# A change to a kernel

A Trainium2 kernel in raw Bass. Each change is traced through the code before it is run; then its result is given, and at the end why.

## The inputs

From the reference program:

~~~python
kernel_name = 'mk_gnn_resnorm_d2_gnn_r16_8ba629'
~~~

The reference program's inputs, by name, type and shape:

~~~text
x: float32 [6250, 64]
src: int32 [200000]
dst: int32 [200000]
edge_attr_16: float32 [200000, 16]
L0_gnn_W_l1: float32 [128, 64]
L0_gnn_b_l1: float32 [128]
L0_gnn_W_r1: float32 [128, 64]
L0_gnn_W_l2: float32 [64, 128]
L0_gnn_b_l2: float32 [64]
L0_gnn_W_r2: float32 [64, 128]
L1_gnn_W0: float32 [64, 144]
L1_gnn_b0: float32 [64]
L1_gnn_W1: float32 [64, 144]
L1_gnn_b1: float32 [64]
L1_gnn_W2: float32 [64, 144]
L1_gnn_b2: float32 [64]
L1_gnn_g0: float32 [64]
L1_gnn_be0: float32 [64]
L1_gnn_g1: float32 [64]
L1_gnn_be1: float32 [64]
~~~

## The kernel

This version passes the check below. Parts that the changes do not touch are left out, as marked.

~~~python
import math
from contextlib import ExitStack
import concourse.bass as bass
from concourse import mybir
N = 6250
E = 200000
NT = 49
NP = NT * 128
SW = 256
NST = 25
LASTW = NP - 24 * SW
TAIL = N - 48 * 128
# ... lines 13 to 22 left out
def bands(a, b):
    mu = [upto(d) - upto(a) for d in range(a, b + 1)]
    ns = max(1, math.ceil(most(mu[-1]) / 128))
    found = []
    for j in range(ns):
        met = [i for i in range(b - a) if most(mu[i + 1]) > 128 * j and mu[i] - Z * math.sqrt(mu[i]) < 128 * (j + 1)]
        if j == 0:
            met.append(0)
        if j == ns - 1:
            met.append(b - a - 1)
        found.append(((a + min(met)) // 4, (a + max(met)) // 4 - (a + min(met)) // 4 + 1))
    return found
def cut(a, b):
    best = {b: (0.0, [])}
    for x in range(b - 4, a - 4, -4):
        options = []
        for y in range(x + 4, b + 1, 4):
            w = bands(x, y)
            if max(q for _, q in w) <= 4:
                options.append((sum(150 + 26 * q for _, q in w) + best[y][0], [(x, y, w)] + best[y][1]))
        best[x] = min(options, key=lambda o: o[0])
    return best[a][1]
BANK = 32
WINDOWS = [w for a in range(0, NP, BANK) for w in cut(a, a + BANK)]
SLOT = [(x // 4, j, qa, width, j == 0, j == len(w) - 1) for x, y, w in WINDOWS for j, (qa, width) in enumerate(w)]
NS = len(SLOT)
TS = -(-NS // 128)
HS = 64
NH = -(-NS // HS)
# ... lines 52 to 74 stand in the diff
PD = 32
NPW = NP // PD
PJ = [max(1, math.ceil(most(upto(PD * (w + 1)) - upto(PD * w)) / 128)) for w in range(NPW)]
PSLOT = [(w, j) for w in range(NPW) for j in range(PJ[w])]
NPS = len(PSLOT)
CH = 32
NCH = -(-NPS // CH)
PT = -(-NPW // 128)
PIECES = []
for _c in range(NCH):
    _p = []
    for _i, (_w, _j) in enumerate(PSLOT[_c * CH:_c * CH + CH]):
        if _p and _p[-1][0] == _w:
            _p[-1][2] += 1
        else:
            _p.append([_w, _j, _j + 1, _i])
    PIECES.append(_p)
LANDED = [sum(16 * len(PIECES[c]) for c in range(i % 3, i + 1, 3)) for i in range(NCH)]
CHUNKS = [range(max(0, h - 1) * NCH // (NH - 1), h * NCH // (NH - 1)) for h in range(NH)]
f32, f16, f8, i32, i16, u8, u16 = (mybir.dt.float32, mybir.dt.float16, mybir.dt.float8e4, mybir.dt.int32,
                                   mybir.dt.int16, mybir.dt.uint8, mybir.dt.uint16)
ALU = mybir.AluOpType
ACT = mybir.ActivationFunctionType
AX = mybir.AxisListType
ROUNDS = [(2, (0, 2)), (2, (4, 6)), (2, (8, 10)), (2, (12,)), (3, (1, 3)), (3, (5, 7)), (3, (9, 11))]
CHECKED = [(p, b) for p, blocks in ROUNDS for b in blocks]
EARLY = 3584
FOLD = [(0, 13), (13, 25), (25, 37), (37, 49)]
# ... lines 103 to 106 left out
def spread(m, name, cnt, a, b):
    x = (m["ea_sum"][32, :] if name == "ea_sum" else m[name])[a:b]
    return x.rearrange("(p c) -> p c", p=16), cnt[:, 0:(b - a) // 16]
def scratch(x):
    return x[:].rearrange("p a b -> p (a b)").bitcast(f32).rearrange("p (a b) -> p a b", b=64)
def gnn(nc, ins, out):
    ctx = ExitStack()
    with ctx:
        def sb(name, shape, dt=f32):
            return ctx.enter_context(nc.sbuf_tensor(name, shape, dt))
        def sem(name):
            return ctx.enter_context(nc.semaphore(name))
        m = {
            "adj": nc.dram_tensor("adj", [NST, 128, NT * SW], f8, kind="Internal").ap(),
# ... lines 121 to 139 left out
            "gb": sb("gb", [64, 4]),
            "flag": sb("flag", [1, 2], i32),
            "Ares": sb("Ares", [128, RB, 2, NT * SW], f8),
            "s_st": [sem(f"s_st{i}") for i in range(2)],
            "s_eo": [sem(f"s_eo{i}") for i in range(2)],
            "s_res": [sem(f"s_res{i}") for i in range(RB)],
            "csum": sb("csum", [16, 2, 4]),
            "s_cl": sem("s_e_cl"),
            "s_cr": sem("s_e_cr"),
            "s_cd": sem("s_e_cd"),
        }
        build(nc, ins, m)
        layers(nc, ins, m, out)
def build(nc, ins, m):
    ctx = ExitStack()
    with ctx:
        def sb(name, shape, dt=f32):
            return ctx.enter_context(nc.sbuf_tensor(name, shape, dt))
        def ps(name, shape, dt=f32):
            return ctx.enter_context(nc.psum_tensor(name, shape, dt))
        def sem(name):
            return ctx.enter_context(nc.semaphore(name))
        taken = [0] * RB
        def within(i, shape, dt):
            size = math.prod(shape[1:]) * mybir.dt.size(dt)
            at = taken[i]
            taken[i] = at + -(-size // 32) * 32
            assert taken[i] <= 2 * NT * SW
# ... lines 168 to 174 stand in the diff
        off = within(0, [128, TS], f32)
        nb = within(0, [128, TS], f32)
        io = within(0, [128, 46, 16], i16)
        L = within(0, [128, TS + PT], f32)
        Lo = within(0, [128, TS + PT], f32)
        Li = within(0, [128, TS + PT], i32)
        c2 = within(0, [128, TS + PT], f32)
        sti = within(0, [128, TS], i32)
        jk = within(0, [128, RW], f16)
        G = within(0, [128, 4, RW], i32)
        rows = within(0, [128, 4, 128, 2], i32)
        nat = within(0, [128, 2, 2, 128], f32)
        vs = within(0, [128, 3, 2, 128], i16)
# ... lines 188 to 196 stand in the diff
        A = within(2, [128, 8, 128], u16)
        B = within(2, [128, 8, 128], u16)
        Bv = within(2, [128, 8, 128], u16)
        Bt = within(2, [128, 2, 128, 8], u16)
        ohd = within(2, [128, 4, PD, CH], f16)
        pb = within(2, [128, NPS], i16)
# ... lines 203 to 209 stand in the diff
        eax = sb("eax", [128, 2, CH, 16])
        ea_flat = sb("ea16", [128, 4, CH * 33 + 95], f16)
        ea16 = ea_flat[:, :, 0:CH * 33].rearrange("p g (k c) -> p g k c", c=33)
        PW = [ps(f"PW{i}", [128, 512]) for i in range(RING)]
        PT_ = ps("PT", [128, 2, 128])
        PA = [ps(f"PA{i}", [128, 512]) for i in range(2)]
        s_ends = sem("s_ends")
        s_con = sem("s_con")
        s_io = sem("s_io")
        s_id = sem("s_id")
        s_x = sem("s_x")
        s_w = sem("s_w")
        s_L = sem("s_L")
        s_G = [sem(f"s_G{i}") for i in range(4)]
        s_sti = sem("s_sti")
        s_rows = [sem(f"s_rows{i}") for i in range(4)]
        s_nat = sem("s_nat")
        s_tp = sem("s_tp")
        s_tab = sem("s_tab")
        s_dig = sem("s_dig")
        s_one = sem("s_one")
        s_own = sem("s_own")
        s_sm = sem("s_sm")
        s_tr = sem("s_tr")
        s_oh = sem("s_oh")
        s_pe = sem("s_pe")
        s_wev = sem("s_wev")
        s_un = sem("s_un")
        s_st, s_eo = m["s_st"], m["s_eo"]
        s_psd = sem("s_psd")
        s_str = sem("s_str")
        s_el = [sem(f"s_el{i}") for i in range(3)]
        s_ones = sem("s_ones")
        s_hi = sem("s_hi")
        s_lo = sem("s_lo")
        s_pp = sem("s_pp")
        s_eas = sem("s_eas")
        s_xh = sem("s_xh")
        s_xd = sem("s_xd")
        s_xl = sem("s_xl")
        SEQ = [0, 1, *range(TS, TS + PT), *range(2, TS)]
        NTH = {t: i for i, t in enumerate(SEQ)}
        stage_end = [max(LAST_OF[8 * st:8 * st + 8]) // HS for st in range(NST)]
        pa_end = [max(c for c in range(NCH) for p in PIECES[c] if p[0] // 8 == st) for st in range(NST)]
        def unpacked_after(h):
            return [st for st in range(NST) if (stage_end[st] == h - 1 if h < NH else stage_end[st] >= h - 1)]
# ... lines 256 to 262 stand in the diff
            sp.dma_start(ends[:], ins["ends"].broadcast_to([128, NR])).then_inc(s_ends, 16)
            sp.dma_start(ww[:], ins["c_ww"]).then_inc(s_ends, 16)
            sp.dma_start(off[:], ins["c_off"]).then_inc(s_ends, 16)
# ... lines 266 to 272 stand in the diff
                sp.dma_start(m[name][:], ins["c_" + name]).then_inc(s_w, 16)
            sp.dma_start(m["b2"][:], ins["c_b2"].broadcast_to([128, 64])).then_inc(s_w, 16)
            for i in range(3):
                sp.dma_start(m["ws"][i][:], ins[f"c_ws{i}"]).then_inc(s_w, 16)
                sp.dma_start(m["wc"][i][:], ins[f"c_wc{i}"]).then_inc(s_w, 16)
            sp.wait_ge(s_sti, NTH[TS + PT - 1] + 1)
            with nc.allow_non_contiguous_dma(reason="small table"):
                sp.dma_start(m["starts"].rearrange("(t p) -> p t", p=128), wsti[:]).then_inc(s_psd, 16)
            sp.wait_ge(s_psd, 16)
            sp.dma_start(startr[:], m["starts"][0:NPW].rearrange("(o a) -> o a", o=1)).then_inc(s_str, 16)
            sp.wait_ge(s_str, 16)
            at = {}
            for c in range(NCH):
                new = [w for w, _, _, _ in PIECES[c] if w not in at]
                if new:
                    _, values = nc.values_load_multi_w_load_instructions(
                        startr[0:1, new[0]:new[-1] + 1], engines=[mybir.EngineType.SP], min_val=0, max_val=E,
                        skip_runtime_bounds_check_because="a count of at most E edges")
                    at.update(zip(new, values))
                if c == NCH - 4:
                    for i in range(2):
                        sp.wait_ge(s_eo[i], 16 * (EARLY // SW // 2))
                    there, here = spread(m, "ea_sum", cnt, 0, EARLY)
                    sp.dma_start(here, there).then_inc(m["s_cl"], 16)
                if c >= 3:
                    sp.wait_ge(s_lo, c - 2)
                for w, j0, j1, i in PIECES[c]:
                    src = ins["erow"][bass.ds(at[w], 128 * PJ[w]), :].rearrange("(p j) f -> p j f", j=PJ[w])
                    sp.dma_start(eaf[:, c % 3, i:i + j1 - j0, :], src[:, j0:j1, :]).then_inc(s_el[c % 3], 16)
            sp.wait_ge(m["s_cr"], 4)
            there, here = spread(m, "rc_d", cnt, 0, EARLY)
            sp.dma_start(there, here).then_inc(m["s_cd"], 16)
            for b in range(RB - 1):
# ... lines 306 to 311 stand in the diff
                    sp.wait_ge(s_st[h], 16 * (b + 1))
                    sp.dma_start(m["Ares"][:, b, h, :], m["adj"][2 * b + h]).then_inc(m["s_res"][b], 16)
        @block.gpsimd
        def _(g):
            def first(t):
                i = NTH[t]
                g.wait_ge(s_L, i + 1)
                if i >= 4:
                    g.wait_ge(s_sti, i - 3)
                nc.gpsimd.indirect_dma_start(
                    out=G[:, i % 4, :], out_offset=None, in_=ins["dst"][0:NR * RW].rearrange("(a b) -> a b", b=RW),
                    in_offset=bass.IndirectOffsetOnAxis(ap=Li[:, t:t + 1], axis=0)).then_inc(s_G[i % 4], 16)
            def second(t):
                g.wait_ge(s_sti, NTH[t] + 1)
                if t >= 4:
                    g.wait_ge(s_nat, t - 3)
                nc.gpsimd.indirect_dma_start(
                    out=rows[:, t % 4].rearrange("p a b -> p (a b)"), out_offset=None, in_=ins["pairs"],
                    in_offset=bass.IndirectOffsetOnAxis(ap=sti[:, t:t + 1], axis=0)).then_inc(s_rows[t % 4], 16)
            def keep(st):
                n = NT * (SW if st < NST - 1 else LASTW)
                g.wait_ge(s_un, st + 1)
                g.dma_start(m["adj"][st, :, 0:n].bitcast(u8), stage[st % 2][:, 0:n // 2].bitcast(u8)).then_inc(s_st[st % 2], 16)
            nc.gpsimd.memset(ea_flat[:], 1.0).then_inc(s_ones, 1)
            for t in SEQ[0:4]:
                first(t)
            second(0)
            second(1)
            first(2)
# ... lines 341 to 344 left out
            for h in range(NH + 2):
# ... lines 346 to 349 left out
                for st in unpacked_after(h) if h <= NH else []:
                    keep(st)
                if h >= 1 and h <= NH:
# ... lines 353 to 357 left out
        def _(v):
# ... lines 359 to 365 left out
            def first(t):
# ... lines 367 to 369 left out
                if t < TS:
                    own(nc.vector.tensor_scalar(Lo[:, t:t + 1], L[:, t:t + 1], float(RW), off[:, t:t + 1], ALU.mult,
                                                ALU.add))
                else:
                    own(nc.vector.tensor_single_scalar(Lo[:, t:t + 1], L[:, t:t + 1], float(RW), ALU.mult))
            def second(t):
# ... lines 376 to 379 left out
                at = sti[:, t:t + 1] if t < TS else wsti[:, t - TS:t - TS + 1]
                nc.vector.tensor_tensor(at, Lo[:, t:t + 1], c2[:, t:t + 1], ALU.add).then_inc(s_sti, 1)
# ... lines 382 to 385 left out
                node, src, d = vs[:, t % 3, 0, :], vs[:, t % 3, 1, :], dig[:]
                op = nc.vector.tensor_scalar
                op(d[:, 0], src, 0x70, None, ALU.bitwise_and)
                op(d[:, 1], src, 0x0E, None, ALU.bitwise_and)
                op(d[:, 2], src, 0x1F00, None, ALU.bitwise_and)
                op(d[:, 3], node, -4, None, ALU.bitwise_and)
                op(d[:, 4], node, 4, 0x20, ALU.logical_shift_left, ALU.bitwise_and)
                op(d[:, 5], node, 6, 0x40, ALU.logical_shift_left, ALU.bitwise_and)
                op(d[:, 6], src, 3, 8, ALU.logical_shift_left, ALU.bitwise_and)
                op(d[:, 7], src, 4, 8, ALU.logical_shift_right, ALU.bitwise_and).then_inc(s_dig, 1)
                v.wait_ge(s_dig, 2 * t + 1)
                tt = nc.vector.tensor_tensor
                own(tt(d[:, 4:6], d[:, 4:6], base[:], ALU.bitwise_or))
                tt(d[:, 4:6], d[:, 4:6], d[:, 6:8], ALU.logical_shift_left).then_inc(s_dig, 1)
            def onehot(to, n, first_, table):
                shape = [128, n, 8, 16]
                return nc.vector.tensor_tensor(
                    to.rearrange("p v (g s) -> p v g s", s=16),
                    io[:, first_:first_ + n, :].rearrange("p v (o s) -> p v o s", o=1).broadcast_to(shape),
                    table.rearrange("p (o g s) -> p o g s", o=1, s=16).broadcast_to(shape), ALU.is_equal)
            def valued(to, of, n, table):
                return nc.vector.tensor_tensor(
                    to, of, table.bitcast(u16).rearrange("p (o s) -> p o s", o=1).broadcast_to([128, n, 128]), ALU.mult)
            def small(t):
                v.wait_ge(s_dig, 2 * t + 2)
                if t:
                    v.wait_ge(s_tr, t)
                d, w = dig[:], wide(t)
# ... lines 414 to 428 stand in the diff
                    v.wait_ge(s_pe, HS * (h - 1))
                if h % 2 == 0:
                    v.wait_ge(s_tr, t + 1)
                    v.wait_ge(s_sm, t + 1)
                shape = [128, HS, 8, 4, 2]
                nc.vector.tensor_tensor(
                    lo[:, h % 2].rearrange("p s (i j e) -> p s i j e", i=8, e=2),
# ... lines 436 to 444 stand in the diff
                v.wait_ge(s_wev, min(NBK, 8 * st + 8))
                if st >= 2:
                    v.wait_ge(s_st[st % 2], 16 * (st // 2))
                if st == 0:
                    v.wait_ge(s_xl, 1)
                of = packed[:, st % 4, 0:NT * n // 4].rearrange("p (h a q) -> p a h q", h=NT, a=2)
                to = stage[st % 2][:, 0:NT * n // 2].rearrange("p (h z a q) -> p z a h q", h=NT, z=2, a=2)
                nc.vector.tensor_scalar(to[:, 0], of, 0x0F0F, None, ALU.bitwise_and)
                nc.vector.tensor_scalar(to[:, 1], of, 4, 0x0F0F, ALU.logical_shift_right,
                                        ALU.bitwise_and).then_inc(s_un, 1)
            def attributes(c):
                n = min(CH, NPS - c * CH)
                r = c % 4
                v.wait_ge(s_el[c % 3], LANDED[c])
                if c >= 4:
# ... lines 460 to 468 stand in the diff
            nc.vector.memset(base[:, 0], 0x40)
            nc.vector.memset(base[:, 1], 0x08)
            v.wait_ge(s_ends, 48)
            for t in SEQ[0:4]:
                first(t)
            first(2)
            second(0)
            second(1)
            for t in range(TS, TS + PT):
                second(t)
            first(3)
            v.wait_ge(s_io, 48)
            digits(0)
            small(0)
            second(2)
            first(4)
            digits(1)
            second(3)
            for h in range(NH):
                t = h // 2
                large(h)
                if h == 0:
                    v.wait_ge(s_xh, 1)
                    nc.vector.tensor_tensor(scratch(m["Xop"][1]), m["R"][:], m["Xop"][0][:, :, 0:64],
                                            ALU.subtract).then_inc(s_xd, 1)
                for c in CHUNKS[h]:
                    attributes(c)
                if h % 2 == 0 and t + 1 < TS:
                    small(t + 1)
                if h % 2 and t + 2 < TS:
                    digits(t + 2)
                if h % 2 and t + 5 < TS:
                    first(t + 5)
                if h % 2 and t + 4 < TS:
                    second(t + 4)
                for st in unpacked_after(h):
                    unpack(st)
                if h == NH - 1:
                    v.wait_ge(m["s_cl"], 16)
                    counts(nc, v, cnt[:], m["csum"][:, 0, :], m["s_cr"])
            for st in unpacked_after(NH):
                unpack(st)
            v.wait_ge(s_w, 16 * 15)
            nc.vector.tensor_scalar(m["wl1"][:], m["wl1"][:], m["scl"][:, 0:1], None, ALU.mult)
            for i in range(3):
                nc.vector.tensor_scalar(m["ws"][i][:], m["ws"][i][:], m["scl"][:, 0:1], None, ALU.mult)
                nc.vector.tensor_scalar(m["wc"][i][:], m["wc"][i][:], m["scl"][0:97, 1:2], None, ALU.mult)
        @block.tensor
        def _(pe):
            def turn(t):
                pe.wait_ge(s_nat, t + 1)
                if t >= 1:
                    pe.wait_ge(s_tab, t)
# ... lines 522 to 527 stand in the diff
            turn(2)
            begun = -1
            for h in range(NH):
                if h % 2 == 0 and h // 2 + 3 < TS:
                    turn(h // 2 + 3)
                pe.wait_ge(s_oh, h + 1)
                for k in range(h * HS, min(NS, h * HS + HS)):
                    _, _, qa, w, start, stop = SLOT[k]
                    bank = qa // 8
                    if bank > begun:
# ... lines 538 to 555 stand in the diff
                    pe.wait_ge(s_lo, c + 1)
                    n = min(CH, NPS - c * CH)
                    for i in range(n):
                        w, j = PSLOT[c * CH + i]
                        st = w // 8
                        if j == 0 and w % 8 == 0 and st >= 2:
                            pe.wait_ge(s_eas, st - 1)
                        last = nc.tensor.matmul(PA[st % 2][:, w % 8 * PD:w % 8 * PD + PD],
                                                ea_flat[:, c % 4, i * 33:i * 33 + 128], ohd[:, c % 4, :, i],
                                                start=j == 0, stop=j == PJ[w] - 1)
                    last.then_inc(s_pp, 1)
        @block.scalar
        def _(act):
            def natural(t):
                act.wait_ge(s_rows[t % 4], 16 * (t // 4 + 1))
                if t >= 2:
                    act.wait_ge(s_tp, t - 1)
                nc.scalar.activation(nat[:, t % 2, 0, :], rows[:, t % 4, :, 0], ACT.Identity, bias=nb[:, t:t + 1])
                nc.scalar.copy(nat[:, t % 2, 1, :], rows[:, t % 4, :, 1]).then_inc(s_nat, 1)
            def table(t):
                act.wait_ge(s_tp, t + 1)
                if t >= 3:
                    act.wait_ge(s_dig, 2 * (t - 2) - 1)
                nc.scalar.copy(vs[:, t % 3], PT_[:]).then_inc(s_tab, 1)
            def across(t):
                act.wait_ge(s_sm, t + 1)
                if t >= 2:
                    act.wait_ge(s_oh, 2 * (t - 1))
                nc.scalar.copy(At[:, t % 2], A[:].rearrange("p i (s o) -> p s i o", o=1).broadcast_to([128, 128, 8, 2]))
                nc.scalar.copy(Bt[:, t % 2], Bv[:].rearrange("p j s -> p s j")).then_inc(s_tr, 1)
            def high(c):
                n = min(CH, NPS - c * CH)
# ... lines 588 to 595 left out
            def evacuate(b):
# ... lines 597 to 601 left out
                to = packed[:, st % 4, 0:NT * n].rearrange("p (h q) -> p h q", h=NT)[:, :, o:o + 8]
                nc.scalar.activation(to, PW[b % RING][:, 0:416].rearrange("p (q h) -> p h q", h=52)[:, 0:NT], ACT.Copy,
# ... lines 604 to 623 left out
            for h in range(NH + 1):
                if h < NH:
                    for c in CHUNKS[h]:
                        high(c)
                while g < NBK and LAST_OF[g] // HS <= h - 1:
# ... lines 629 to 641 left out
def counts(nc, v, cnt, total, s_cr):
    nc.vector.tensor_reduce(total, cnt.rearrange("p (c i) -> p i c", i=4), AX.X, ALU.add).then_inc(s_cr, 1)
    v.wait_ge(s_cr, 1)
    nc.vector.tensor_single_scalar(cnt, cnt, 1.0, ALU.max).then_inc(s_cr, 1)
    v.wait_ge(s_cr, 2)
    nc.vector.reciprocal(cnt, cnt).then_inc(s_cr, 1)
    v.wait_ge(s_cr, 3)
    nc.vector.tensor_single_scalar(cnt, cnt, 1 / CS, ALU.mult).then_inc(s_cr, 1)
def layers(nc, ins, m, out):
    ctx = ExitStack()
    with ctx:
        def sb(name, shape, dt=f32):
            return ctx.enter_context(nc.sbuf_tensor(name, shape, dt))
        def ps(name, shape, dt=f32):
            return ctx.enter_context(nc.psum_tensor(name, shape, dt))
        def sem(name):
            return ctx.enter_context(nc.semaphore(name))
        t = {
            "Ares": m["Ares"],
            "Aring": sb("Aring", [128, 2, 2, NT * SW], f8),
            "S": sb("S", [128, 2, 512]),
            "rc": sb("rc", [128, 2, 512]),
            "cnt": sb("cnt", [16, NP // 16]),
# ... lines 665 to 683 left out
            "s_ar": [[sem(f"s_ar{i}_{h}") for h in range(2)] for i in range(2)],
# ... lines 685 to 688 left out
            "s_cd": sem("s_cd"),
# ... lines 690 to 695 left out
        t["acc"] = t["hT"][:].rearrange("p a b -> p (a b)").bitcast(u16)[:, 0:13 * SW // 2]
        sets = [{}, {}, {}]
        def pick(k):
            def get(name):
                if name not in sets[k]:
                    sets[k][name] = sem(f"q{k}_{name}")
# ... lines 702 to 714 left out
        slow.append(Stage())
        setup(nc, ins, m, t, lambda: list(sets[2].values()), slow[-1])
        for p in range(5):
            slow.append(Stage())
            general(nc, ins, m, t, p, pick(2), slow[-1])
            slow.append(Stage())
            propagate(nc, ins, m, t, p, pick(p % 2), out,
                      lambda p=p: [*sets[2].values(), *sets[1 - p % 2].values()], slow[-1])
            if p in (2, 3):
                slow.append(Stage())
# ... lines 725 to 735 left out
        with nc.Block() as block:
            @block.sync
            def _(sp):
                wrong = sp.value_load(m["flag"][0:1, 0:1], min_val=0, max_val=1)
                with sp.If(wrong == 1):
                    for k, part in enumerate(slow):
# ... lines 742 to 744 left out
            def _(g):
                wrong = g.value_load(m["flag"][0:1, 0:1], min_val=0, max_val=1)
                with g.If(wrong == 1):
                    for k, part in enumerate(slow):
# ... lines 749 to 751 left out
            def _(v):
                wrong = v.value_load(m["flag"][0:1, 0:1], min_val=0, max_val=1)
                with v.If(wrong == 1):
                    for k, part in enumerate(slow):
# ... lines 756 to 758 left out
            def _(pe):
                wrong = pe.value_load(m["flag"][0:1, 0:1], min_val=0, max_val=1)
                with pe.If(wrong == 1):
                    for k, part in enumerate(slow):
# ... lines 763 to 765 left out
            def _(act):
                wrong = act.value_load(m["flag"][0:1, 0:1], min_val=0, max_val=1)
                with act.If(wrong == 1):
                    for k, part in enumerate(slow):
# ... lines 770 to 785 left out
def restart(nc, ins, m, t, used):
    clear, load = Stage(), Stage()
    @clear.gpsimd
    def _(g):
# ... lines 790 to 793 left out
    def _(sp):
        sp.dma_start(m["R"][:], ins["x"].rearrange("(t p) f -> p t f", p=128)).then_inc(t["s_again"], 16)
    @load.vector
    def _(v):
        v.wait_ge(t["s_again"], 16)
        nc.vector.tensor_tensor(m["R"][:], m["R"][:],
                                m["b2"][:].rearrange("p (o f) -> p o f", o=1).broadcast_to([128, NT, 64]), ALU.add)
    return clear, load
def general(nc, ins, m, t, p, sem, block):
# ... lines 803 to 825 left out
    def _(sp):
# ... lines 827 to 852 left out
    def _(g):
# ... lines 854 to 871 left out
    def _(v):
        if p >= 1:
            X = m["Xop"][p % 2]
            nc.vector.scalar_tensor_tensor(scratch(m["Xop"][(p + 1) % 2]), X[:, :, 64:128], 1 / LO,
                                           X[:, :, 0:64], ALU.mult, ALU.add).then_inc(s_y, 1)
# ... lines 877 to 880 left out
        for h, half in enumerate(halves):
# ... lines 882 to 884 left out
            with v.Fori(0, nch):
# ... lines 886 to 888 left out
                for b in half:
                    v.wait_ge(s_go, 1).then_inc(s_go, -1)
                    nc.vector.tensor_scalar(goh, gio, gf[:, 0:1], -512.0 * b, ALU.subtract,
                                            ALU.is_equal).then_inc(s_oh, 1)
# ... lines 893 to 898 left out
            for i, b in enumerate(half):
# ... lines 900 to 902 left out
                if p in (0, 1):
# ... lines 904 to 909 left out
                    nc.vector.tensor_tensor(goh[0:64, 0:n], flat[i][:, 0:n], w, ALU.mult).then_inc(s_k, 1)
# ... lines 911 to 921 left out
    def _(pe):
        pe.wait_ge(s_k, 1)
        for h, half in enumerate(halves):
            if h:
                pe.wait_ge(s_zz, 2)
            for i, b in enumerate(half):
                last = nc.tensor.matmul(flat[i], msg[:, 0:rows], goh, start=True, stop=False)
            last.then_inc(s_k2, 1)
            with pe.Fori(0, nch):
                for i, b in enumerate(half):
# ... lines 932 to 935 left out
            for i, b in enumerate(half):
                last = nc.tensor.matmul(flat[i], msg[:, 0:rows], goh, start=False, stop=True)
            last.then_inc(s_z, 1)
# ... lines 939 to 946 left out
def setup(nc, ins, m, t, past, block):
# ... lines 948 to 950 left out
    def _(g):
# ... lines 952 to 960 left out
    def _(sp):
# ... lines 962 to 964 left out
        there, here = spread(m, "ea_sum", t["cnt"], 0 if slow else EARLY, NP)
# ... lines 966 to 970 left out
    def _(pe):
        for i in range(3):
            last = nc.tensor.matmul(t["PB"][:, i:i + 1], m["wc"][i][64:97, :], m["scl"][64:97, 2:3], start=True,
                                    stop=True)
        last.then_inc(s_bp, 1)
    @block.scalar
    def _(act):
        act.wait_ge(s_bp, 1)
        nc.scalar.copy(t["bag"][:, 4:7], t["PB"][:, 0:3])
def multiply(nc, t, a, x, b, tiles):
    n = blk(b)
    for h in tiles:
# ... lines 983 to 988 left out
        last = nc.tensor.matmul(o, x[:, h, :], rhs, start=h == 0, stop=h == NT - 1)
    if h == NT - 1:
        last.then_inc(t["s_mm"], 1)
def propagate(nc, ins, m, t, p, sem, out, past, block):
    F, R, Xop, Xnew = m["F"], m["R"], m["Xop"][p % 2], m["Xop"][(p + 1) % 2]
    S, rc, hT, dd, sq, stt = (t[k] for k in ("S", "rc", "hT", "dd", "sq", "st"))
    PM, PC, PH, PG = t["PM"], t["PC"], t["PH"], t["PG"]
# ... lines 996 to 998 left out
    s_S = sem("S")
# ... lines 1000 to 1024 left out
    def _(sp):
        def factors(b):
# ... lines 1027 to 1031 left out
            sp.dma_start(rc[0:rows, b % 2, 0:n], src.broadcast_to([rows, n])).then_inc(s_c[b % 2], 16)
        def late_factors():
            sp.wait_ge(t["s_cr"], 4)
            there, here = spread(m, "rc_d", t["cnt"], 0 if slow else EARLY, NP)
            sp.dma_start(there, here).then_inc(t["s_cd"], 16)
            sp.wait_ge(t["s_cd"], 16)
        if p == 0:
            if slow:
                late_factors()
            else:
                sp.wait_ge(m["s_cd"], 16)
# ... lines 1043 to 1056 left out
        for b in range(NB):
            nxt = b + 2 if b + 2 < NB else b + 2 - (NB - RB)
            if b >= RB and not slow and not (b + 2 >= NB and p == 4):
                i = ring(b)[0]
                sp.wait_ge(t["s_mm"], mm0 + b + 1)
                if (p, b) in CHECKED:
                    sp.wait_ge(t["s_ck"], CHECKED.index((p, b)) + 1)
# ... lines 1064 to 1072 left out
    def _(g):
# ... lines 1074 to 1101 left out
    def landed(engine, b):
# ... lines 1103 to 1107 left out
        if b < NB - 1:
            lag = sum(1 for z in range(p) if ((NB - RB) * z + NB - 1 - RB) % 2 == i)
# ... lines 1110 to 1112 left out
    def _(pe):
# ... lines 1114 to 1124 left out
        def post(b):
# ... lines 1126 to 1137 left out
            elif p == 1:
# ... lines 1139 to 1141 left out
                for j in range(q):
                    last = nc.tensor.matmul(PG[b % 2][0:P, j, 0:64], S[:, b % 2, j * 128:j * 128 + P],
                                            m["istk"][:], start=True, stop=True)
                last.then_inc(s_g, 1)
# ... lines 1146 to 1151 left out
        def post2(b):
            n, P = tiles(b)
            if p == 0:
# ... lines 1155 to 1157 left out
                for j in range(n):
                    last = nc.tensor.matmul(PG[b % 2][0:P, j, :], hT[:, b % 2, j * 128:j * 128 + P],
                                            m["w2"][:], start=True, stop=True)
                last.then_inc(s_g, 1)
            elif p == 1:
# ... lines 1163 to 1165 left out
                for j in range(n):
                    last = nc.tensor.transpose(t["PB"][:, j * 128:j * 128 + P], R[0:P, 4 * b + j, :],
                                               m["ident"][0:P, 0:P])
                last.then_inc(s_t, 1)
            elif p == 4:
# ... lines 1171 to 1173 left out
                for j in range(n):
                    last = nc.tensor.transpose(PG[b % 2][0:P, j, 0:64],
                                               F[0:64, b * 512 + j * 128:b * 512 + j * 128 + P],
                                               m["ident"][0:64, 0:64])
                last.then_inc(s_g, 1)
        def ahead(first, end):
            for h in range(first, end):
# ... lines 1181 to 1202 left out
    def _(v):
# ... lines 1204 to 1209 left out
        def norm(b, P, n, final):
            x = R[0:P, 4 * b:4 * b + n, :]
            d, q, s = dd[0:P, b % 2, 0:n, :], sq[0:P, b % 2, 0:n, :], stt[0:P, b % 2]
            def wide(a):
                return a.rearrange("p (n o) -> p n o", o=1).broadcast_to([P, n, 64])
            own(nc.vector.tensor_reduce(s[:, 0, 0:n], x, AX.X, ALU.add))
            own(nc.vector.tensor_single_scalar(s[:, 1, 0:n], s[:, 0, 0:n], -1.0 / 64, ALU.mult))
# ... lines 1217 to 1219 left out
            own(nc.vector.tensor_tensor(q, d, d, ALU.mult))
# ... lines 1221 to 1223 left out
            return nc.vector.tensor_tensor(d if final else x, d, wide(s[:, 1, 0:n]), ALU.mult)
# ... lines 1225 to 1228 left out
        def sums(b):
# ... lines 1230 to 1237 left out
            to = S[:, b % 2, 0:n]
            if slow:
                v.sem_inc(s_S, 1)
            else:
                for h in range(0, n, SW):
                    w = min(SW, n - h)
                    part = natural(to[:, h:h + w])
                    of = by_quad(PM[b % 2][:, h:h + w])
                    if p <= 1:
                        last = nc.vector.tensor_tensor(part, of, natural(rc[:, b % 2, h:h + w]), ALU.mult)
                    else:
                        own(nc.vector.tensor_single_scalar(part, of, 1 / CS, ALU.mult))
                if p >= 2:
                    last = nc.vector.tensor_tensor(to[0:64], to[0:64], F[0:64, c:c + n], ALU.add)
                last.then_inc(s_S, 1)
# ... lines 1253 to 1255 left out
            else:
                nc.vector.scalar_tensor_tensor(F[0:64, c:c + n], rc[0:64, b % 2, 0:n], 1.0, F[0:64, c:c + n],
                                               ALU.add, ALU.mult).then_inc(s_r, 1)
        def check(b):
# ... lines 1260 to 1262 left out
            r = next(i for i, (q, blocks) in enumerate(ROUNDS) if q == p and b in blocks)
# ... lines 1264 to 1266 left out
            for s in range(2 if b < NB - 1 else 1):
                n = stage_width(2 * b + s) // 4
                of = a[:, s, 0:NT * 4 * n].bitcast(u16).rearrange("p (h z q) -> p h z q", h=NT, z=2)
                to = t["acc"].rearrange("p (h z q) -> p h z q", h=13, z=2)[:, :, :, 0:n]
                for h0, h1 in FOLD:
                    if new and s == 0 and h0 == 0:
                        if n < 64:
                            own(nc.vector.memset(t["acc"], 0))
                        own(nc.vector.tensor_copy(to, of[:, h0:h1]))
                    else:
                        own(nc.vector.tensor_tensor(to[:, 0:h1 - h0], to[:, 0:h1 - h0], of[:, h0:h1], ALU.add))
            v.sem_inc(t["s_ck"], 1)
        def tell(i):
# ... lines 1280 to 1284 left out
            if i == 8:
# ... lines 1286 to 1288 left out
                own(nc.vector.tensor_tensor(fl[:, 8:12], fl[:, 0:4], fl[:, 4:8], ALU.is_equal))
                own(nc.vector.tensor_reduce(fl[:, 12:13], fl[:, 4:8], AX.X, ALU.add))
                own(nc.vector.tensor_single_scalar(fl[:, 12:13], fl[:, 12:13], float(E), ALU.is_equal))
                own(nc.vector.tensor_reduce(fl[:, 13:14], fl[:, 8:13], AX.X, ALU.min))
                own(nc.vector.tensor_single_scalar(m["flag"][:, 0:1], fl[:, 13:14], 0.5, ALU.is_lt))
        def rest(b):
# ... lines 1295 to 1297 left out
            def split(x):
# ... lines 1299 to 1301 left out
                nc.vector.tensor_single_scalar(Xnew[0:P, c, 64:128], low, LO, ALU.mult).then_inc(s_x, 1)
# ... lines 1303 to 1325 left out
        if p == 0:
            if not slow:
                own(nc.vector.tensor_tensor(R[:], R[:],
                                            m["b2"][:].rearrange("p (o f) -> p o f", o=1).broadcast_to([128, NT, 64]),
                                            ALU.add))
            v.wait_ge(t["s_cl"], 16)
            counts(nc, v, spread(m, "rc_d", t["cnt"], 0 if slow else EARLY, NP)[1], t["csum"][:, 1, :], t["s_cr"])
# ... lines 1333 to 1342 left out
        if p in (2, 3):
# ... lines 1344 to 1349 left out
            own(nc.vector.tensor_tensor(bag[:, 2:3], bag[:, 2:3], m["gb"][:, 2 * l:2 * l + 1], ALU.mult))
            own(nc.vector.tensor_tensor(bag[:, 1:2], bag[:, 0:1], bag[:, 2:3], ALU.mult))
# ... lines 1352 to 1361 left out
    def lanes(act, r):
        act.wait_ge(t["s_ck"], sum(len(blocks) for _, blocks in ROUNDS[:r + 1]))
# ... lines 1364 to 1371 left out
    def _(act):
        for b in range(NB):
            for r, (q, blocks) in enumerate(ROUNDS):
# ... lines 1375 to 1407 left out
def normalise(nc, m, t, p, sem, block):
    F, Xop, low, bag = m["F"], m["Xop"][(p + 1) % 2], t["sq"], t["bag"]
    s_a = sem("na")
# ... lines 1411 to 1418 left out
    def _(act):
# ... lines 1420 to 1430 left out
    def _(pe):
        for b in range(NB + 2):
# ... lines 1433 to 1442 left out
            for j in range(n):
                last = nc.tensor.transpose(t["PG"][b % 2][0:P, j, 0:64],
                                           F[0:64, b * 512 + j * 128:b * 512 + j * 128 + P],
                                           m["ident"][0:64, 0:64])
            last.then_inc(s_t, 1)
    @block.vector
    def _(v):
# ... lines 1450 to 1459 left out
def kernel(**inputs):
    import numpy as np
    import concourse.bacc as bacc
    from concourse.bass_utils import run_bass_kernel_spmd
    a = {k: np.asarray(v) for k, v in inputs.items()}
    arr = {
        "src": np.pad(a["src"], (0, EP - E)),
        "dst": np.pad(a["dst"], (0, EP - E), constant_values=2 * N),
        "ea": np.pad(a["edge_attr_16"], ((0, EP - E), (0, 0))),
        "x": np.pad(a["x"], ((0, NP - N), (0, 0))),
        "c_wl1": np.concatenate([a["L0_gnn_W_l1"].T] * 2, 0),
        "c_wr1": a["L0_gnn_W_r1"].T,
        "c_w2": np.concatenate([a["L0_gnn_W_l2"].T, a["L0_gnn_W_r2"].T], 1),
        "c_b1": a["L0_gnn_b_l1"][:, None],
        "c_b2": a["L0_gnn_b_l2"][None, :],
        "c_gb": np.stack([a["L1_gnn_g0"], a["L1_gnn_be0"], a["L1_gnn_g1"], a["L1_gnn_be1"]], 1),
    }
    for i in range(3):
        w, b = a[f"L1_gnn_W{i}"], a[f"L1_gnn_b{i}"]
        arr[f"c_ws{i}"] = np.concatenate([w[:, 64:128].T] * 2, 0)
        arr[f"c_wc{i}"] = np.concatenate([w[:, 0:64].T, w[:, 128:144].T, w[:, 128:144].T, b[None, :]], 0)
    pairs = np.stack([arr["dst"], arr["src"]], 1).astype(np.int32)
    arr["pairs"] = pairs
    arr["erow"] = np.concatenate([arr["ea"].astype(np.float32), pairs[:, 0:1].view(np.float32)], 1)
    arr["xT"] = arr["x"].T
    arr["ends"] = pairs[RW - 1:NR * RW:RW, 0][None, :]
    tab = np.zeros((3, TS * 128), np.float32)
    for i, k in enumerate(ORDER):
        q0, j, qa = SLOT[k][0:3]
        tab[:, i] = 4 * q0, 128 * j, -4 * qa
    ww, arr["c_off"], arr["c_nb"] = tab.reshape(3, TS, 128).transpose(0, 2, 1)
    pw = (PD * np.arange(PT * 128, dtype=np.float32)).reshape(PT, 128).T
# ... lines 1492 to 1498 stand in the diff
    arr["c_id"] = eye
    sel = np.zeros((128, 128), np.float32)
    sel[96] = 1
    arr["c_sel"] = sel
    arr["c_istk"] = np.concatenate([eye[:64, :64], eye[:64, :64] / np.float32(LO)], 0)
    scl = np.ones((128, 4), np.float32)
    scl[64:, 0] = 1 / LO
    scl[80:96, 1] = 1 / LO
    scl[0:33, 2] = 0
    scl[32, 2] = 1
    scl[64:80, 2] = 1
    scl[80:96, 2] = 0
    scl[96, 2] = 1
    arr["c_scl"] = scl
    nc = bacc.Bacc("TRN2", target_bir_lowering=False, num_devices=1)
    arrays, ins = {}, {}
    for name, v in arr.items():
        v = np.ascontiguousarray(v)
        arrays["in_" + name] = v
        ins[name] = nc.dram_tensor("in_" + name, v.shape, mybir.dt.from_np(v.dtype), kind="ExternalInput").ap()
    out = nc.dram_tensor("out", [N, 64], f32, kind="ExternalOutput").ap()
    gnn(nc, ins, out)
    r = run_bass_kernel_spmd(nc, [arrays], core_ids=[0])
    return r.results[0]["out"]
~~~

## The check

Each version is built for the chip and then run in the instruction-level simulator with its race detector on. The run must end, and the outputs must be finite and agree with the reference within bounds. A version can fail by a data race, a semaphore race, a deadlock, NaN or inf, wrong values, a read of memory that it has not written, or a refusal by the build. The simulator fills memory that was never written with NaN and refuses most reads of bytes that still belong to an earlier tile.

## Change 1, to the kernel above

~~~diff
--- before.py
+++ after.py
@@ -52,23 +52,26 @@
 NBK = NP // BANK
 RING = 5
 LAST_OF = [max(k for k in range(NS) if SLOT[k][2] // 8 == b) for b in range(NBK)]
+def pairs(n):
+    return n + n % 2
 ORDER = []
 PLACE = {}
 SEGS = []
 for _h in range(NH):
-    _left = sorted(range(_h * HS, min(NS, _h * HS + HS)), key=lambda k: -SLOT[k][3])
-    _at, _i, _segs = 0, 0, []
-    for _w in range(4, 0, -1):
-        _n = sum(SLOT[k][3] >= _w for k in _left)
-        _n = min(len(_left), _n + _n % 2)
-        if _n:
-            for _k in _left[:_n]:
-                PLACE[_k] = (_i + _left.index(_k), _left.index(_k), _at, _n)
-            ORDER += _left[:_n]
-            _segs.append((_i, _n, _w, _at))
-            _left, _i, _at = _left[_n:], _i + _n, _at + 26 * _w * _n
-    SEGS.append((_segs, _at))
-QW = max(_at for _, _at in SEGS)
+    _k = sorted(range(_h * HS, min(NS, _h * HS + HS)), key=lambda k: -SLOT[k][3])
+    _n = [pairs(sum(SLOT[k][3] > d for k in _k)) for d in range(4)]
+    _step = 26 * _n[1]
+    _segs = [(d, 0, _n[d], d * _step) for d in (1, 2, 3) if _n[d]] + ([(0, 0, _n[1], 0)] if _n[1] else [])
+    _rest = 26 * (_n[0] - _n[1])
+    _hole = [(at + 26 * n, 26 * (_n[1] - n)) for _, _, n, at in _segs if _n[1] - n]
+    _at = next((at for at, size in _hole if size >= _rest), max((at + 26 * n for _, _, n, at in _segs), default=0))
+    if _rest:
+        _segs.append((0, _n[1], _n[0] - _n[1], _at))
+    for _i, _x in enumerate(_k):
+        PLACE[_x] = (_i, _i // 2 * 52 if _i < _n[1] else _at + (_i - _n[1]) // 2 * 52, _i % 2, _step)
+    ORDER += _k
+    SEGS.append(_segs)
+QW = max(at + 26 * n for segs in SEGS for _, _, n, at in segs)
 RW = 448
 NR = -(-E // RW)
 EP = 216064
@@ -168,7 +171,6 @@
             x = m["Ares"][0:shape[0], i].rearrange("p s c -> p (s c)")[:, at:at + size].bitcast(dt)
             names = "abcde"[:len(shape) - 1]
             return x.rearrange(f"p ({' '.join(names)}) -> p {' '.join(names)}", **dict(zip(names, shape[1:])))
-        cnt = sb("cnt_early", [16, EARLY // 16])
         wsti = sb("wsti", [128, PT], i32)
         ends = within(0, [128, NR], i32)
         ww = within(0, [128, TS + PT], f32)
@@ -188,9 +190,10 @@
         dig = within(0, [128, 8, 128], i16)
         base = within(0, [128, 2, 128], i16)
         warm = within(0, [128, TS], f32)
-        iop = within(0, [128, PD, CH], i16)
+        iop = within(0, [128, PD, 2], i16)
+        cnt = within(0, [16, EARLY // 16], f32)
         vd = within(0, [128, 2, CH], i16)
-        H = within(1, [128, 2, 26, 128], u16)
+        H = within(1, [128, 2, HS, 26, 2], u16)
         D = within(1, [128, 4, 128], u16)
         Dv = within(1, [128, 2, 4, 128], u16)
         At = within(1, [128, 2, 128, 8, 2], u16)
@@ -203,7 +206,7 @@
         startr = within(2, [1, NPW], i32)
         eas = within(2, [33, 2, SW], f32)
         lo = sb("lo", [128, 2, HS, 64], u16)
-        key = sb("key", [128, 2, QW], u16)
+        key = sb("key", [128, 2 * QW], u16)
         packed = m["F"][:].bitcast(u16).rearrange("p (r c) -> p r c", r=4)
         stage = [m["Xop"][1][:].rearrange("p a b -> p (a b)").bitcast(u16), sb("stage", [128, NT * SW // 2], u16)[:]]
         eaf = sb("eaf", [128, 3, CH, 17])
@@ -256,7 +259,7 @@
         def sums_after(h):
             return [st for st in range(NST) if pa_end[st] in CHUNKS[h]]
         def wide(t):
-            return max(w for h in (2 * t, 2 * t + 1) if h < NH for _, _, w, _ in SEGS[h][0])
+            return max(d + 1 for h in (2 * t, 2 * t + 1) if h < NH for d, _, _, _ in SEGS[h])
         block = ctx.enter_context(nc.Block(no_gpsimd_drain=True))
         @block.sync
         def _(sp):
@@ -266,7 +269,7 @@
             sp.dma_start(nb[:], ins["c_nb"]).then_inc(s_con, 16)
             sp.dma_start(m["ident"][:], ins["c_id"]).then_inc(s_id, 16)
             sp.dma_start(io[:], ins["c_io"].rearrange("p (a b) -> p a b", b=16)).then_inc(s_io, 16)
-            sp.dma_start(iop[:], ins["c_iop"].rearrange("p (a b) -> p a b", b=CH)).then_inc(s_io, 16)
+            sp.dma_start(iop[:], ins["c_iop"].rearrange("p (a b) -> p a b", b=2)).then_inc(s_io, 16)
             sp.dma_start(pb[:], ins["c_pb"].broadcast_to([128, NPS])).then_inc(s_io, 16)
             sp.dma_start(m["R"][:], ins["x"].rearrange("(t p) f -> p t f", p=128)).then_inc(s_x, 16)
             for name in ("sel", "istk", "scl", "wl1", "wr1", "w2", "b1", "gb"):
@@ -306,6 +309,7 @@
                 if b == 0:
                     sp.wait_ge(s_sm, TS)
                     sp.wait_ge(s_lo, NCH)
+                    sp.wait_ge(m["s_cd"], 16)
                 else:
                     sp.wait_ge(s_oh, NH)
                 for h in range(2):
@@ -414,15 +418,13 @@
                 onehot(B[:], 8, 8, d[:, 1])
                 wait = tick(onehot(D[:, 0:w], w, 42, d[:, 3]))
                 onehot(A[:], 8, 0, d[:, 0])
-                onehot(H[:, t % 2], 26, 16, d[:, 2])
+                shape = [128, HS, 26, 2]
+                nc.vector.tensor_tensor(
+                    H[:, t % 2], io[:, 16:42, 0:2].rearrange("p v (o e) -> p o v e", o=1).broadcast_to(shape),
+                    d[:, 2].rearrange("p (q o e) -> p q o e", o=1, e=2).broadcast_to(shape), ALU.is_equal)
                 v.wait_ge(s_own, wait)
                 valued(Bv[:], B[:], 8, d[:, 4])
                 valued(Dv[:, t % 2, 0:w], D[:, 0:w], w, d[:, 5]).then_inc(s_sm, 1)
-            def outer(to, a, b, na, nb_, n):
-                return nc.vector.tensor_tensor(
-                    to.rearrange("p (a b s) -> p a b s", a=na, b=nb_),
-                    a.rearrange("p a (o s) -> p a o s", o=1).broadcast_to([128, na, nb_, n]),
-                    b.rearrange("p (o b) s -> p o b s", o=1).broadcast_to([128, na, nb_, n]), ALU.mult)
             def large(h):
                 t, at = h // 2, h % 2 * HS
                 if h >= 2:
@@ -436,9 +438,12 @@
                     At[:, t % 2, at:at + HS].rearrange("p s i (o e) -> p s i o e", o=1).broadcast_to(shape),
                     Bt[:, t % 2, at:at + HS].rearrange("p s (o j e) -> p s o j e", o=1, e=2).broadcast_to(shape),
                     ALU.mult)
-                for i, n, w, o in SEGS[h][0]:
-                    last = outer(key[:, h % 2, o:o + 26 * w * n], Dv[:, t % 2, 0:w, at + i:at + i + n],
-                                 H[:, t % 2, :, at + i:at + i + n], w, 26, n)
+                for d, i, n, o in SEGS[h]:
+                    o, i = o + h % 2 * QW, i + at
+                    last = nc.vector.tensor_tensor(
+                        key[:, o:o + 26 * n].rearrange("p (q v e) -> p q v e", v=26, e=2),
+                        Dv[:, t % 2, d, i:i + n].rearrange("p (q o e) -> p q o e", o=1, e=2).broadcast_to(
+                            [128, n // 2, 26, 2]), H[:, t % 2, i // 2:(i + n) // 2], ALU.mult)
                 last.then_inc(s_oh, 1)
             def unpack(st):
                 n = SW if st < NST - 1 else LASTW
@@ -460,9 +465,11 @@
                     v.wait_ge(s_pp, c - 3)
                 own(nc.vector.tensor_tensor(vd[:, c % 2, 0:n], eaf[:, c % 3, 0:n, 16].bitcast(i32),
                                             pb[:, c * CH:c * CH + n], ALU.subtract))
-                nc.vector.tensor_tensor(ohd[:, r, :, 0:n], iop[:, :, 0:n],
-                                        vd[:, c % 2, 0:n].rearrange("p (o s) -> p o s", o=1).broadcast_to([128, PD, n]),
-                                        ALU.is_equal)
+                shape = [128, PD, CH // 2, 2]
+                nc.vector.tensor_tensor(
+                    ohd[:, r].rearrange("p d (q e) -> p d q e", e=2),
+                    iop[:].rearrange("p d (o e) -> p d o e", o=1).broadcast_to(shape),
+                    vd[:, c % 2].rearrange("p (o q e) -> p o q e", o=1, e=2).broadcast_to(shape), ALU.is_equal)
                 v.wait_ge(s_hi, c + 1)
                 nc.vector.scalar_tensor_tensor(ea16[:, r, 0:n, 16:32], ea16[:, r, 0:n, 0:16], -LO, eax[:, c % 2, 0:n, :],
                                                ALU.mult, ALU.add).then_inc(s_lo, 1)
@@ -522,6 +529,15 @@
                 for i in range(2):
                     last = nc.tensor.transpose(PT_[:, i, :], nat[:, t % 2, i, :], m["ident"][:])
                 last.then_inc(s_tp, 1)
+            def columns(buffer, o, odd, step, w):
+                if w == 1:
+                    step = 52
+                if buffer:
+                    end = QW + o + (w - 1) * step + 52
+                    x = key[:, end - w * step:end].rearrange("p (d v e) -> p d v e", d=w, e=2)[:, :, step // 2 - 26:]
+                else:
+                    x = key[:, o:o + w * step].rearrange("p (d v e) -> p d v e", d=w, e=2)[:, :, 0:26]
+                return x[:, :, :, odd:odd + 1].bitcast(f8)
             pe.wait_ge(s_id, 16)
             turn(0)
             turn(1)
@@ -538,18 +554,16 @@
                         begun = bank
                         if bank >= RING:
                             pe.wait_ge(s_wev, bank - RING + 1)
-                    i, x, o, n = PLACE[k]
+                    i, o, odd, step = PLACE[k]
                     if start:
                         seen = qa
                     cuts = [(y, z) for y, z in ((qa, min(seen, qa + w)), (max(seen, qa), qa + w)) if y < z]
                     seen = max(seen, qa + w)
                     for y, z in cuts:
-                        c, o2 = y % 8 * 52, o + 26 * n * (y - qa)
+                        c = y % 8 * 52
                         last = nc.tensor.matmul(
-                            PW[bank % RING][:, c:c + 52 * (z - y)].rearrange("p (u b) -> p u b", b=2),
-                            lo[:, h % 2, i, :].bitcast(f8),
-                            key[:, h % 2, o2:o2 + 26 * (z - y) * n].rearrange("p (u s) -> p u s",
-                                                                             s=n)[:, :, x:x + 1].bitcast(f8),
+                            PW[bank % RING][:, c:c + 52 * (z - y)].rearrange("p (d v b) -> p d v b", d=z - y, b=2),
+                            lo[:, h % 2, i, :].bitcast(f8), columns(h % 2, o + (y - qa) * step, odd, step, z - y),
                             start=start, stop=stop and z == qa + w)
                     last.then_inc(s_pe, 1)
                 for c in CHUNKS[h]:
@@ -1492,7 +1506,7 @@
     arr["c_ww"] = np.concatenate([ww, pw], 1)
     steps = [16 * np.arange(8), 2 * np.arange(8), 256 * np.arange(26), 4 * np.arange(4)]
     arr["c_io"] = np.tile(np.repeat(np.concatenate(steps).astype(np.int16), 16), (128, 1))
-    arr["c_iop"] = np.tile(np.repeat(np.arange(PD, dtype=np.int16), CH), (128, 1))
+    arr["c_iop"] = np.tile(np.repeat(np.arange(PD, dtype=np.int16), 2), (128, 1))
     arr["c_pb"] = np.array([PD * w for w, _ in PSLOT], np.int16)[None, :]
     arr["c_iotaf"] = np.tile(np.arange(512, dtype=np.float32), (128, 1))
     eye = np.eye(128, dtype=np.float32)
~~~

### Trace

1. Hunks in order.
 - Constants: `pairs(n)` is added; `PLACE` becomes (rank, offset, parity, step); `SEGS[h]` is a list of (digit, first, count, offset); `QW` is recomputed.
 - `cnt_early` goes; `cnt` becomes a view in Ares region 0. `iop` shrinks to [128,32,2]. `H` becomes [128,2,64,26,2].
 - `key` becomes [128, 2*QW].
 - `wide` reads the new `SEGS`.
 - The `c_iop` load uses b=2.
 - SP gains `wait_ge(m["s_cd"], 16)` before the Ares block 0 load.
 - `small` writes H pair-interleaved; `outer` goes.
 - `large` writes key per digit.
 - `attributes` compares over the full CH.
 - PE gains `columns`, and its matmul operands change.
 - Host `c_iop` is repeated 2 times.

2. Placement. Take ranks sorted by falling width with counts width>0: 64, >1: 59, >2: 31, >3: 5. Then `_n` = [64,60,32,6] and `_step` = 1560. Segments are (1,0,60,1560), (2,0,32,3120), (3,0,6,4680), (0,0,60,0). `_rest` = 104. The holes start at 3120+832 = 3952 with size 728, and at 4680+156. The first fits, so ranks 60 to 63 go to 3952..4056, below 4680. Nothing overlaps. A hole behind the last digit has no segment after it, and the fallback offset is past every end. With no wide slot, `_segs` is empty and `_at` is 0.

3. Does each slot read what was written? A slot of width w has rank below `_n[w-1]`, so digits 0 to w-1 are written for it. A rank of at least `_n[1]` has width 1 and reads only digit 0 in the rest segment. `_n[1]` is even, so `_i % 2` is the parity inside a pair in both places. These agree.

4. Is an odd last group in bounds? The old code had `min(len(_left), ...)`. Now `pairs` may name one rank more, at most 64 in a group. `tab` has TS*128 columns, zero past NS, and `small` builds D and H over all 128, so that extra column is defined data inside the 64-wide half. No matmul reads it.

5. H. `d[:, 2]` has 128 columns: q=64, e=2, matching HS=64 pairs. `io[:,16:42,0:2]` holds 256*v, whose sixteen copies are equal. Size is 2*64*26*2*2 = 13312 bytes, equal to the old 2*26*128*2. Three free dimensions appear, as in `onehot` with [128,n,8,16]. The write stands before the `s_own` wait and before the increment of `s_sm` on the last `valued`. `large` waits `s_sm >= t+1`; the Trainium skill states that VectorE is strict FIFO, and the H instruction keeps its old position relative to that increment. For h odd, t is unchanged, so the even-h wait covers it.

6. `large` indices. For h=0, at=0: digit 1 writes key[1560:3120] as 30 pairs × 26 × 2, reading H[0:30] and Dv[1, 0:60]. For h=1, at=64: i=64, H[32:62], key from QW+1560. A rest segment reads H[62:64] at 64+60. Element (pair,v,e) lies at 52*pair+2v+e. Shapes agree, all u16 in SBUF, starting in one quadrant. The last-instruction increment remains one per h because `last` is the final loop item, and each h has at least one segment.

7. `columns`. Buffer 0, w=3, o=52: the view is key[52:4732], sliced to 26 v of each 1560, so digit d starts at 52+1560d. Buffer 1: end = QW+52+3120+52, start = end-4680 = QW-1456. The first v kept is 780-26 = 754, or 1508 elements, so digit 0 starts at QW+52. Is the start negative? It is QW+o-step+52, and QW is at least 2*step whenever some slot is wide. The end is bounded by QW plus the extent of a written segment. Buffer 0's view may reach into buffer 1, but at most o+4*step, below 2*QW. The slice drops the foreign columns, so the actual access stays within its buffer.

8. Partial cut. With y above qa, the offset passed is o+(y-qa)*step using the real step, before `columns` sets 52 for w==1. For a width-1 slot with step 0 the factor y-qa is 0. The output has d=z-y, v=26, b=2, giving the same flat order d*52+2v+b as before. The bitcast of a one-element u16 column gives two f8, equal to b. The moving count is at most 208. Start and stop flags are untouched.

9. Key reuse. Before `large(h)`, `v.wait_ge(s_pe, HS * (h - 1))`: at h=2 this is 64, all of h=0's matmuls; h=3 needs 128. PE waits `s_oh >= h+1` before reading. Separate halves keep h and h+1 disjoint, given step 7.

10. `attributes`. Last chunk, n<32: vd[:, c%2] columns past n were written by chunk c-2 with n=32, so they are defined. Chunks 0 and 1 are full. The `own` wait covers the fresh columns. ohd columns past n are written after the `s_pp` wait and never used as operands, since PE takes i<n. `iop` is [32,2] broadcast over 16 pairs, and host `c_iop` has 64 columns, matching the DMA.

11. cnt in region 0. Does anything overwrite or share its bytes? `taken` gives it a private 896 bytes, while iop falls from 2048 to 128, so the region shrinks. The first writer is the `s_cl` DMA; `counts` runs after `s_cl >= 16`, and the outgoing DMA after `s_cr >= 4`. Ares block 0 replaces these bytes; that load now waits for `s_cd >= 16`, which by the Trainium skill's DMA page means all of the transfer has finished. That closes the hazard the move would open. Partitions 0..15 come from `shape[0]`, as with `startr`.

12. Could the wait hang? The `s_cd` transfer is issued earlier on the same SP queue, after `s_cr >= 4`, which `counts` reaches at h=NH-1 without needing Ares. Nothing cycles. The later wait on the same semaphore in `propagate` stays satisfied.

13. Names. The `pairs` local to `kernel` shadows the module function only there, where it is never called. `outer` has no printed caller left. `wide` gives digit+1, the widest slot, as before.

14. Space. QW may grow, because holes replace packing: the example needs 4680+156 = 4836 against about 26*(64+60+32+6) = 4212. That adds 624*2*2 = 2496 bytes, less 896 freed. The RB definition and many tiles are left out, so the total cannot be formed.

15. Weighing. The index arithmetic closes for both buffers. The riskiest new access is the Ares block 0 load over `cnt`, closed by `sp.wait_ge(m["s_cd"], 16)`. The remaining doubt is the unformed space total. The forecast is a pass.

Verdict before the run: it passes the check (chance of passing: 84 in 100).

### Result

The version passed the check. It also gave the right result on a Trainium2 chip.

## Why change 1 passed

A near version failed with a data race:

~~~text
RaceCondition: Single-core race (core 0)
WRITE(Ares) without proper synchronization with prior op READ(Ares) that updates s_e_cd to 16, but this WRITE only waited on s_e_cd >= 0. Both are SDMA packets (numbered per (queue, engine) ring, over the whole run, in the order their producers registered them): prior is packets on HWDGE queue of SP (qSPDynamicHW) engines 0,1,2,3,4,5,6,7,8,9,10,11,12,13,14,15 (#275 on engine 0); current is packets on HWDGE queue of SP (qSPDynamicHW) engines 0,1,2,3,4,5,6,7,8,9,10,11,12,13,14,15 (#277 on engine 0): the two DMAs spray these bytes over their engines differently (or the simulator does not know whi [cut]
[cut]
~~~

From that version to this one:

~~~diff
--- before.py
+++ after.py
@@ -310,4 +310,5 @@
                     sp.wait_ge(s_sm, TS)
                     sp.wait_ge(s_lo, NCH)
+                    sp.wait_ge(m["s_cd"], 16)
                 else:
                     sp.wait_ge(s_oh, NH)
~~~

The riskiest edit moves `cnt` out of `cnt_early` to `within(0, [16, EARLY // 16], f32)`, a view of Ares region 0. SP issues `sp.dma_start(there, here).then_inc(m["s_cd"], 16)`, which reads those bytes, and soon afterwards loads `m["adj"][2 * b + h]` into `m["Ares"][:, b, h, :]` with b = 0, which overwrites them.

Both are DMAs on SP's queue. The Trainium skill's DMA page says a shared engine or queue does not order two DMAs, and that the full semaphore count means the data has landed. The existing waits on `s_sm` and `s_lo` do not cover the outgoing read. Only the added `sp.wait_ge(m["s_cd"], 16)` does.

The near version lacks exactly that line. Its message names a WRITE(Ares) against a prior READ(Ares) that updates `s_e_cd` to 16, while the write waited only for 0. `s_e_cd` is the semaphore behind `m["s_cd"]`, and both sides are packets on SP's HWDGE queue, so the pair is this one.

Before the change, `cnt_early` was a separate tensor and the Ares load could not touch it. The wait cannot hang: its DMA is issued earlier on SP and needs only `s_cr >= 4`, which `counts` reaches without Ares block 0.

The trace in hindsight. The forecast was right. Step 11 decided it: it followed the first writer of `cnt`, the outgoing DMA and the block 0 load, and closed the overlap with the `s_cd` wait; step 12 showed the wait can be met. Recounted: 896 bytes for `cnt`, 13312 for `H`, QW-1456 plus 1508 giving QW+52, and 2496 bytes of growth in step 14's example. Step 14 left the space total open because the RB definition and many tiles are not printed; the passing build settles that it fits.

To carry over. When a buffer moves into memory that a later DMA overwrites, list every DMA that still reads it and check that the overwrite waits for that read's full completion count, even when both DMAs are issued from the same queue, if they spray these bytes over their engines differently.
